# A change to a kernel

A Trainium2 kernel in raw Bass. Each change is traced through the code before it is run; then its result is given, and at the end why.

## The inputs

From the reference program:

~~~python
kernel_name = 'mk_seq_postln_d2_jaxref_r8_558f04'
~~~

The reference program's inputs, by name, type and shape:

~~~text
L0_attn_hidden_states: float32 [4, 512, 512]
L0_attn_Wq: float32 [512, 512]
L0_attn_Wk: float32 [128, 512]
L0_attn_Wv: float32 [128, 512]
L0_attn_Wo: float32 [512, 512]
L0_ffn_gate_qweight: int32 [64, 1376]
L0_ffn_gate_scales: float16 [4, 1376]
L0_ffn_gate_zeros: int32 [4, 172]
L0_ffn_up_qweight: int32 [64, 1376]
L0_ffn_up_scales: float16 [4, 1376]
L0_ffn_up_zeros: int32 [4, 172]
L0_ffn_down_qweight: int32 [172, 512]
L0_ffn_down_scales: float16 [11, 512]
L0_ffn_down_zeros: int32 [11, 64]
L1_attn_w_down: float32 [128, 512]
L1_attn_b_down: float32 [128]
L1_attn_w_up: float32 [512, 128]
L1_attn_b_up: float32 [512]
L1_attn_gate1: float32 []
L1_attn_hy_in_w: float32 [552, 128]
L1_attn_hy_conv_w: float32 [288, 1, 7]
L1_attn_hy_conv_b: float32 [288]
L1_attn_hy_dt_bias: float32 [4]
L1_attn_hy_A_log: float32 [4]
L1_attn_hy_D: float32 [4]
L1_attn_hy_fcD_w: float32 [4, 256]
L1_attn_hy_norm_w: float32 [256]
L1_attn_hy_out_w: float32 [128, 256]
L1_ffn_gate_w: int32 [512, 1792]
L1_ffn_gate_z: int32 [4, 1792]
L1_ffn_gate_s: float32 [4, 1792]
L1_ffn_up_w: int32 [512, 1792]
L1_ffn_up_z: int32 [4, 1792]
L1_ffn_up_s: float32 [4, 1792]
L1_ffn_down_w: int32 [1792, 512]
L1_ffn_down_z: int32 [14, 512]
L1_ffn_down_s: float32 [14, 512]
~~~

## The kernel

This version passes the check below. Parts that the changes do not touch are left out, as marked.

~~~python
from contextlib import ExitStack
import numpy as np
import concourse.bass as bass
from concourse import mybir
F32 = mybir.dt.float32
F16 = mybir.dt.float16
BF16 = mybir.dt.bfloat16
I32 = mybir.dt.int32
ACT = mybir.ActivationFunctionType
ALU = mybir.AluOpType
AX = mybir.AxisListType.X
P = 128
NB, S, D = 4, 512, 512
NI = S // P
NT = NB * NI
KD = D // P
NH, NKV, HD = 32, 8, 16
NREP = NH // NKV
QKV = (NH + 2 * NKV) * HD
QK = (NH + NKV) * HD
VW = 34
W_SCALE = 256.0
INTER0, INTER1 = 1376, 1792
PACK = 8
DM, DIN, DST, NHY = 128, 256, 16, 4
CONV = DIN + 2 * DST
PROJ = 2 * DIN + 2 * DST + 2 * NHY
MASKED = -1e30
EPS = 1e-5
def bcast(ap, axis, n):
    shape = list(ap.shape)
    shape.insert(axis, n)
    return ap.unsqueeze(axis).broadcast_to(shape)
class Own:
    def __init__(self, eng, sem):
        self.eng, self.sem, self.base, self.n = eng, sem, 0, 0
    def did(self, ins):
        ins.then_inc(self.sem, 1)
        self.n += 1
        return self.base + self.n
    def wait(self, mark):
        self.eng.wait_ge(self.sem, mark)
    def link(self, ins):
        self.wait(self.did(ins))
    def enter(self, i, per):
        self.start, self.per = self.base + self.n, per
        self.base, self.n = self.start + i * per, 0
    def leave(self, times):
        assert self.n == self.per, f"steps of the loop's body: {self.n}, not {self.per}"
        self.base, self.n = self.start + times * self.per, 0
class Ffn:
    def __init__(self, inter):
        self.inter = inter
        self.tiles = [(f * P, min(P, inter - f * P)) for f in range(-(-inter // P))]
        self.n = len(self.tiles)
def units_of_batch():
    out = []
    for i in range(NI):
        w = (i + 1) * P
        g = 512 // w
        out += [(i, w, h, g) for h in range(0, NH, g)]
    return out
NLD1 = 16
DVE_LOOP = 109
POOL_LOOP = 48
DVE_LOOP1 = 183
UNITS = units_of_batch()
NU = len(UNITS)
OG = 8
NOG = NH // OG
LAST = {i: max(n for n, u in enumerate(UNITS) if u[0] == i) for i in range(NI)}
OG_END = {}
# ... lines 73 to 76 left out
NGU = 2 * F0.n
H2 = S // 2
G_AT = {1 + 2 * n * 4 // 3: n for n in range(NGU)}
U_AT = {1 + (2 * n + 1) * 4 // 3: n for n in range(NGU)}
OUT6 = [(LAST[i] + 7, LAST[i] + 11) for i in range(NI)]
G_SLOT = {n: u for u, n in G_AT.items()}
GU_BANK = {}
for _u, _n in sorted(G_AT.items()):
    _busy = any(lo - 2 <= _u <= hi for lo, hi in OUT6)
    GU_BANK[_n] = 7 if _busy or GU_BANK.get(_n - 1) == 6 else 6
GU_PREV = {n: max([m for m in range(n) if GU_BANK[m] == GU_BANK[n]], default=None) for n in range(NGU)}
DOWN0 = max(U_AT) + 3
DP = 5
DOWN_AT = {DOWN0 + (DP + 1) * i + k: (i, k) for i in range(NI) for k in range(DP)}
Y_AT = {DOWN0 + (DP + 1) * i + DP: i for i in range(NI)}
FTR_AT = {DOWN0 + 8 + 5 * i: i for i in range(NI - 1)}
UEND = NU + 17
W1C = 448
CHG = [(k, c) for k in "gu" for c in range(0, INTER1, W1C)]
ND1 = 4
NC1R = len(CHG) + ND1
W1_AT = {6 + 7 * c: c for c in range(NC1R)}
HW = INTER0 // 2
CH0 = [(k, g, c, HW) for k in "gu" for g in range(KD) for c in (0, HW)] + [("d", g, 0, D) for g in range(F0.n)]
CH0_AT = {1 + 3 * c: c for c in range(len(CH0))}
F1 = Ffn(INTER1)
NG1 = 2 * F1.n
PASS_AT = (2, 18)
MIX = 34
GU1 = [0, 1] + [at + k for at in PASS_AT for k in range(1, 14)]
GU1_AT = {u: n for n, u in enumerate(GU1)}
assert len(GU1) == NG1
DP1 = 3
DOWN1 = max(GU1) + 2
DOWN1_AT = {DOWN1 + DP1 * i + k: (i, k) for i in range(NB) for k in range(DP1)}
OUT1_AT = {DOWN1 + DP1 * (i + 1): i for i in range(NB)}
UEND1 = DOWN1 + DP1 * (NB + 1) + 1
def build(nc, A):
    ctx = ExitStack()
    sems = {}
    def sem(name):
        if name not in sems:
            sems[name] = ctx.enter_context(nc.semaphore(name))
        return sems[name]
    def allocator(stack):
        return lambda name, shape, dt=F32: stack.enter_context(nc.sbuf_tensor(name, shape, dt))
    f0, f1 = Ffn(INTER0), Ffn(INTER1)
    with ctx:
        sb = allocator(ctx)
        ps = ctx.enter_context(nc.psum_tensor("ps", [P, 8, 512], F32))
        identf = sb("identf", [P, P])
        identh = sb("identh", [P, P], F16)
        identb = sb("identb", [P, P], BF16)
        mask = sb("mask", [P, P], BF16)
        neghalf = sb("neghalf", [P, 4])
        L = ExitStack()
# ... lines 133 to 140 left out
        V = lb("V", [P, NI, NKV, VW], F16)
# ... lines 142 to 159 left out
        LI = ExitStack()
# ... lines 161 to 169 left out
        LS = ExitStack()
# ... lines 171 to 192 left out
        C = ExitStack()
# ... lines 194 to 198 left out
        x3l = cb("x3l", [P, KD, S], F16)
# ... lines 200 to 202 left out
        x2a = cb("x2a", [P, NB, D])
        CX = ExitStack()
        cx = allocator(CX)
        xTb = cx("xTb", [P, KD, S])
        CX.close()
        xraw = cb("xraw", [P, NB, CONV])
        yc = cb("yc", [P, NB, CONV])
        xc = cb("xc", [P, NB, CONV])
        zg = cb("zg", [P, NB, DIN])
# ... lines 212 to 214 left out
        uT = cb("uT", [P, S])
        xmid = cb("xmid", [P, S])
        inwT = cb("inwT", [P, PROJ])
        owT = cb("owT", [P, 2, DM])
        wdT = cb("wdT", [P, KD, DM])
# ... lines 220 to 224 left out
        dtr = cb("dtr", [P, NB, 2 * NHY])
        sm = {n: cb(f"sm_{n}", [P, NB, 2 * NHY]) for n in ("v", "e", "mx", "w", "w2", "p", "dt", "da")}
        CB = cb("CB", [P, 16])
        Rf = cb("Rf", [P, 3, 3, NHY])
        Sb = cb("Sb", [P, 3, 3, NHY])
        M = cb("M", [P, NB, NB, NHY])
# ... lines 231 to 237 left out
        bdn = cb("bdn", [P, 1])
# ... lines 239 to 248 left out
        zs_dram = {k: nc.dram_tensor(f"zs_{k}", [16, INTER0], F16, kind="Internal").ap() for k in "gud"}
        x2_dram = nc.dram_tensor("x2_dram", [NT, P, D], F32, kind="Internal").ap()
        w1_dram = {k: [nc.dram_tensor(f"w1_{k}{p}", [KD, P, INTER1] if k in "gu" else [f1.n, P, D], F16, kind="Internal").ap() for p in "hl"]
                   for k in "gud"}
        w1_rows = {k: A[f"q1{k}"].rearrange("(g p) n -> g p n", p=P) for k in "gud"}
        x2_blocks = x2_dram.rearrange("(l i) p d -> i p l d", l=NB)
# ... lines 255 to 257 left out
        def w1_chunk(f, c):
            last = isinstance(f, int) and f == NB - 1
            if c < len(CHG):
                k, c0 = CHG[c]
                return k, 0 if last else f + 1, slice(c0, c0 + W1C), W1C
            return "d", ND1 * f + c - len(CHG), slice(0, D), D
        def one(ap, g, cols):
            return ap[bass.ds(g, 1), :, cols].rearrange("o p n -> (o p) n")
        NC1L = len(CHG) + f1.n - ND1 * (NB - 1)
        NC1 = NC1R * (NB - 1) + NC1L
        def gu_bank(b, n):
            return GU_BANK[n] if b is not None else 6 + n % 2
        def down_bank(b, i):
            return 7 if b is not None else 6 + i % 2
        def rows0(k, g):
            return min(P, INTER0 - g * P) if k == "d" else P
# ... lines 274 to 280 left out
        def xs_b(m):
            return bcast(xc[:, m, 0:DIN].rearrange("p (h c) -> p h c", h=NHY), 1, NB)
        def m_b(m):
            return bcast(M[:, :, m, :], 3, DIN // NHY)
        def w1_load(sp, c, k, g, cols, n):
            sp.wait_ge(sem("w1_lo"), c)
            sp.sem_inc(sem("sp_seen"), 1)
            sp.dma_start(vq[:, 0:n].bitcast(I32), one(w1_rows[k], g, cols)).then_inc(sem("ld_w1c"), 16)
            sp.dma_start(vz[:, 0:n], A[f"z1{k}"][bass.ds(g, 1), cols].rearrange("o n -> (o n)").partition_broadcast(P)).then_inc(sem("ld_w1c"), 16)
            sp.dma_start(vs[:, 0:n], A[f"s1{k}"][bass.ds(g, 1), cols].rearrange("o n -> (o n)").partition_broadcast(P)).then_inc(sem("ld_w1c"), 16)
        def w1_store(sp, c, k, g, cols, n):
            sp.wait_ge(sem("w1_lo"), c + 1)
            sp.sem_inc(sem("sp_seen"), 1)
            sp.dma_start(one(w1_dram[k][0], g, cols), vh[:, 0:n]).then_inc(sem("st_w1"), 16)
            sp.dma_start(one(w1_dram[k][1], g, cols), vl[:, 0:n]).then_inc(sem("st_w1"), 16)
        def sp_round(sp, f, last=False):
            n = NC1L if last else NC1R
            for c in range(n + 1):
                if c < n:
                    w1_load(sp, NC1R * f + c, *w1_chunk(f, c))
                if c:
                    w1_store(sp, NC1R * f + c - 1, *w1_chunk(f, c - 1))
        def load_x(sp, b):
            sp.wait_ge(sem("x1_sum"), NI * b)
            sp.sem_inc(sem("sp_seen"), 1)
            sp.dma_start(xin[:, :, :], x_rows[bass.ds(b, 1)].rearrange("o p i d -> (o p) i d")).then_inc(sem("ld_x"), 16)
        @block.sync
        def _(sp):
# ... lines 309 to 345 left out
            ld.append((owT[:, :, :], A["owT"].rearrange("(k p) n -> p k n", p=P)))
            ld.append((wdT[:, :, :], A["wdT"].rearrange("(k p) n -> p k n", p=P)))
            ld.append((wuT[:, :], A["wuT"]))
            ld.append((bup[:, :], A["bup"].partition_broadcast(P)))
# ... lines 350 to 352 left out
            for half in range(2):
                ld.append((A8[:, half * NHY:half * NHY + NHY], A["Alog"].partition_broadcast(P)))
                ld.append((dtb8[:, half * NHY:half * NHY + NHY], A["dtb"].partition_broadcast(P)))
            ld.append((D4[:, :], A["D"].partition_broadcast(P)))
            ld.append((nw[:, :], A["nw"]))
            ld.append((bdn[:, :], A["bdn"].rearrange("(p o) -> p o", o=1)))
            ld.append((al[:, 0:1], A["gate"].partition_broadcast(P)))
            assert len(ld) == NLD1
            for dst, src in ld:
                sp.dma_start(dst, src).then_inc(sem("ld_w1"), 16)
            sp.dma_start(x2a[:, :, :], x2_blocks[0]).then_inc(sem("ld_x2"), 16)
            sp.wait_ge(sem("st_w1"), 32 * NC1)
            for k in "gud":
                for part in range(2):
                    sp.dma_start(w1[k][part][:, :, :], w1_dram[k][part].rearrange("g p n -> p g n")).then_inc(sem("ld_wf"), 16)
            def results(f):
                for l in range(NB):
                    sp.wait_ge(sem("out_ready"), NB * f + l + 1)
                    sp.sem_inc(sem("sp_seen"), 1)
                    sp.dma_start(out_tiles[l, bass.ds(f, 1)].rearrange("o p d -> (o p) d"), x3r[:, l, :]).then_inc(sem("st_out"), 16)
            with sp.Fori(0, NI - 1) as f:
                sp.wait_ge(sem("x3_sum"), NB * (f + 1))
                sp.sem_inc(sem("sp_seen"), 1)
                sp.dma_start(x2a[:, :, :], x2_blocks[bass.ds(f + 1, 1)].rearrange("o p l d -> (o p) l d")).then_inc(sem("ld_x2"), 16)
                results(f)
            results(NI - 1)
            sp.wait_ge(sem("st_out"), 16 * NT)
        def w1_prep(pool, own, c, n):
            pool.wait_ge(sem("ld_w1c"), 48 * (c + 1))
            q, z, hi, lo = (t[:, 0:n] for t in (vq, vz, vh, vl))
            own.link(pool.tensor_tensor(q.bitcast(I32), q.bitcast(I32), z, ALU.subtract))
            pool.sem_inc(sem("w1_i"), 1)
            own.link(pool.tensor_scalar(q, q.bitcast(I32), W_SCALE, 0.0, ALU.mult, ALU.add))
            own.link(pool.tensor_tensor(q, q, vs[:, 0:n], ALU.mult))
            pool.sem_inc(sem("w1_i"), 1)
            pool.wait_ge(sem("st_w1"), 32 * c)
            pool.sem_inc(sem("w1_i"), 1)
            own.link(pool.tensor_scalar(hi, q, 1.0, 0.0, ALU.mult, ALU.add))
            pool.tensor_tensor(lo, q, hi, ALU.subtract).then_inc(sem("w1_lo"), 1)
        def round_pool(pool, own, b, f):
            if b is not None and f is not None:
                pool.wait_ge(sem("fxl"), NI * b)
                pool.sem_inc(sem("stk_free"), 1)
                pool.memset(stk[:, :, 0, 1, :, :], 0.0)
                pool.memset(stk[:, :, 1, 0, :, :], 0.0).then_inc(sem("stk_zero"), 1)
            for u in range(UEND):
                if f is None and u in CH0_AT:
                    k, g, c0, n = CH0[CH0_AT[u]]
                    r = rows0(k, g)
# ... lines 402 to 416 left out
                if f is not None:
# ... lines 418 to 423 left out
                    if u - 1 in Y_AT:
# ... lines 425 to 427 left out
                        pool.wait_ge(sem("x2_done"), NI * f + i + 1)
                        pool.dma_start(x2_dram[bass.ds(NI * f + i, 1)].rearrange("o p d -> (o p) d"), x1r[:, i, :]).then_inc(sem("st_x2"), 16)
        def round1_pool(pool, s, f):
            for u in range(UEND1):
# ... lines 432 to 442 left out
                if s is not None:
                    for p in range(2):
                        q, at = 2 * s + p, u - PASS_AT[p]
                        if at == 1:
                            pool.wait_ge(sem("h_raw"), q + 1)
                            for j in (1, 2, 3):
                                ins = pool.tensor_tensor(conv_t[j], xraw[:, 0:NB - j, :], bcast(convw[:, 3 - j, :], 1, NB - j), ALU.mult)
                            ins.then_inc(sem("h_taps"), 1)
                        if at == 9:
                            pool.wait_ge(sem("h_M"), q + 1)
                            for m, t in ((3, yp[:, :, :]), (2, yq)):
                                pool.tensor_tensor(t.rearrange("p l (h c) -> p l h c", h=NHY), xs_b(m), m_b(m), ALU.mult).then_inc(sem("h_yp"), 1)
                        if at == 12:
                            pool.wait_ge(sem("h_ss"), q + 1)
                            pool.sem_inc(sem("h_ss_seen"), 1)
                            pool.tensor_scalar(rs[:, :], ss[:, :], 1.0 / DIN, EPS, ALU.mult, ALU.add).then_inc(sem("h_ve"), 1)
                            pool.wait_ge(sem("h_ve"), q + 1)
                            pool.tensor_tensor(rs[:, :], rs[:, :], neghalf[:, :], ALU.pow).then_inc(sem("h_rs"), 1)
# ... lines 461 to 463 left out
        def layer1_pool(pool):
            pool.wait_ge(sem("loop_act"), 1)
            pool.wait_ge(sem("loop_dve"), 1)
            pool.wait_ge(sem("loop_pe"), 1)
            round1_pool(pool, 0, None)
            with pool.Fori(0, NI - 1) as f:
                round1_pool(pool, f + 1, f)
            round1_pool(pool, None, NI - 1)
        @block.gpsimd
        def _(pool):
            own = Own(pool, sem("own_pool"))
            own.did(pool.memset(identf[:, :], 0.0))
            own.did(pool.memset(identh[:, :], 0.0))
            own.did(pool.memset(identb[:, :], 0.0))
            own.link(pool.memset(mask[:, :], 0.0))
            for t in (identf, identh, identb):
                own.did(pool.affine_select(out=t[:, :], in_=t[:, :], compare_op=ALU.not_equal, fill=1.0, base=0,
                                           pattern=[[-1, P]], channel_multiplier=1))
            own.did(pool.affine_select(out=mask[:, :], in_=mask[:, :], compare_op=ALU.is_ge, fill=MASKED, base=0,
                                       pattern=[[-1, P]], channel_multiplier=1))
            own.did(pool.memset(neghalf[:, :], -0.5))
            own.did(pool.memset(V[:, :, :, 2 * HD + 1:VW], 0.0))
            own.did(pool.memset(stk[:, :, :, :, :, :], 0.0))
            own.link(pool.memset(V[:, :, :, 2 * HD:2 * HD + 1], 1.0))
            pool.sem_inc(sem("consts"), 1)
            round_pool(pool, own, 0, None)
            with pool.Fori(0, NB - 1) as f:
                own.enter(f, POOL_LOOP)
                round_pool(pool, own, f + 1, f)
                own.leave(NB - 1)
            round_pool(pool, own, None, NB - 1)
            pool.sem_inc(sem("loop_pool"), 1)
            layer1_pool(pool)
        def stage_act(act, b, i):
# ... lines 498 to 505 left out
            vp = ps[:, 1 + 2 * (i % 2), QK - 512:QKV - 512].rearrange("p (g c) -> p g c", g=NKV)
            act.activation(V[:, i, :, 0:HD], vp, ACT.Copy).then_inc(sem("st_hi"), 1)
            for gi in (0, 2):
                act.wait_ge(sem("str"), 4 * NI * b + 4 * i + gi + 1)
                dst = (qT if gi < 2 else kT)[:, 0:8, i * P:(i + 1) * P]
                act.activation(dst, ps[:, 4, :].bitcast(F16).rearrange("p (a n) -> p a n", a=8), ACT.Copy).then_inc(sem("ste_act"), 1)
        def projections_act(act, b):
            for i in range(NI):
                act.wait_ge(sem("xtr"), NI * b + i + 1)
                if i >= 2:
                    act.wait_ge(sem("proj"), NI * b + i - 1)
                act.activation(xT[:, i % 2, :, :].rearrange("p k n -> p (k n)"), ps[:, 6 + i % 2, :], ACT.Copy).then_inc(sem("xte"), 1)
                if i >= 1:
                    stage_act(act, b, i - 1)
            stage_act(act, b, NI - 1)
        def ffn0_input_act(act, b, i):
            act.wait_ge(sem("ftr"), NI * b + i + 1)
            act.activation(xh[:, :, i * P:(i + 1) * P], ps[:, 6, :].rearrange("p (k n) -> p k n", k=KD), ACT.Copy).then_inc(sem("fxh"), 1)
        def round_act(act, b, f):
            if b is not None:
                projections_act(act, b)
            for u in range(UEND):
# ... lines 528 to 534 left out
                if b is not None:
                    if 2 <= u <= NU + 1:
# ... lines 537 to 539 left out
                        if v >= 3:
                            act.wait_ge(sem("pv"), NU * b + v - 2)
                        act.activation(pth[:, v % 3, 0:g * w], ps[:, 2 + v % 2, 0:g * w], ACT.Copy).then_inc(sem("pth"), 1)
                    if u < NU:
                        i, w, h0, g = UNITS[u]
# ... lines 545 to 547 left out
                        for x in range(g):
                            ins = act.activation(Pe[:, u % 2, x * w:(x + 1) * w], ps[:, u % 2, x * w:(x + 1) * w], ACT.Exp,
                                                 bias=nmax[:, u % 4, x:x + 1])
                        ins.then_inc(sem("exp"), 1)
                    for i in range(NI):
                        if u == LAST[i] + 8:
                            act.wait_ge(sem("atr"), NI * b + i + 1)
                            act.activation(aT[:, :, :].rearrange("p k n -> p (k n)"), ps[:, 6, :], ACT.Copy).then_inc(sem("ate"), 1)
                    if u - 1 in FTR_AT:
                        ffn0_input_act(act, b, FTR_AT[u - 1])
                if f is not None:
                    if u - 3 in U_AT:
# ... lines 560 to 562 left out
                        act.wait_ge(sem("f0_prod"), NGU * f + n + 1)
                        act.activation(int0[0][0:r, j, half * H2:half * H2 + H2], prod[0:r, n % 2, :], ACT.Copy).then_inc(sem("f0_hi"), 1)
                    if u in Y_AT:
                        i = Y_AT[u]
                        act.wait_ge(sem("f0_down"), NI * f + i + 1)
                        if i >= 2:
                            act.wait_ge(sem("x2_sum"), NI * f + i - 1)
                        act.activation(y16[:, i % 2, :], ps[:, down_bank(b, i), :], ACT.Copy, scale=1.0 / W_SCALE).then_inc(sem("y16"), 1)
            if b is not None:
                ffn0_input_act(act, b, NI - 1)
        def round1_act(act, s, f):
            for u in range(UEND1):
                if f is not None:
                    if u - 1 in GU1_AT:
                        n = GU1_AT[u - 1]
                        act.wait_ge(sem("f1_gu"), NG1 * f + n + 1)
                        if n >= 2:
                            act.wait_ge(sem("f1_prod"), NG1 * f + n - 1)
                        act.activation(sg1[:, n % 2, :], ps[:, n % 2, 0:H2], ACT.Silu, scale=1.0 / W_SCALE).then_inc(sem("f1_sg"), 1)
                    if u - 2 in GU1_AT:
                        n = GU1_AT[u - 2]
                        j, half = divmod(n, 2)
                        act.wait_ge(sem("f1_prod"), NG1 * f + n + 1)
                        act.activation(int1[0][:, j, half * H2:half * H2 + H2], prod1[:, n % 2, :], ACT.Copy).then_inc(sem("f1_hi"), 1)
                if s is not None:
                    if u == 0:
                        for l in range(NB):
                            act.wait_ge(sem("c1_tr"), NB * s + l + 1)
                            act.activation(xTb[:, :, l * P:(l + 1) * P], ps[:, 2 + l, :].rearrange("p (k n) -> p k n", k=KD), ACT.Copy).then_inc(sem("c1_te"), 1)
                    if u == 1:
                        act.wait_ge(sem("c1_dn"), s + 1)
                        act.activation(xmid[:, :], ps[:, 6, :], ACT.Gelu, bias=bdn[:, 0:1]).then_inc(sem("xmid"), 1)
                    for p in range(2):
                        q, at = 2 * s + p, u - PASS_AT[p]
                        if at == 0:
                            act.wait_ge(sem("h_in"), q + 1)
                            act.activation(xraw[:, :, 0:DIN], ps[:, 2:2 + NB, DIN:2 * DIN], ACT.Copy)
                            bc = ps[:, 7, 0:NB * 64].rearrange("p (l c) -> p l c", l=NB)
                            act.activation(xraw[:, :, DIN:CONV], bc[:, :, 0:2 * DST], ACT.Copy)
                            act.activation(dtr[:, :, :], bc[:, :, 2 * DST:2 * DST + 2 * NHY], ACT.Copy).then_inc(sem("h_raw"), 1)
                            act.activation(zg[:, :, :], ps[:, 2:2 + NB, 0:DIN], ACT.Silu).then_inc(sem("h_z"), 1)
                        if at == 2:
                            act.wait_ge(sem("h_v"), q + 1)
                            act.activation(sm["e"][:, :, :], sm["e"][:, :, :], ACT.Exp, scale=-1.0).then_inc(sem("h_e"), 1)
                        if at == 3:
                            act.wait_ge(sem("h_conv"), q + 1)
                            act.activation(xc[:, :, :], yc[:, :, :], ACT.Silu).then_inc(sem("h_x"), 1)
                        if at == 4:
                            act.wait_ge(sem("h_adt"), q + 1)
                            act.activation(sm["da"][:, :, :], sm["da"][:, :, :], ACT.Exp).then_inc(sem("h_da"), 1)
                        if at == 12:
                            act.wait_ge(sem("h_y"), q + 1)
                            for l in range(NB):
                                ins = act.activation(ty[:, l, :], yy[:, l, :], ACT.Square, accum_out=ss[:, l:l + 1])
                            ins.then_inc(sem("h_ss"), 1)
                        if at == 14:
                            act.wait_ge(sem("h_ytr"), q + 1)
                            act.activation(yT[:, :, :], ps[:, 2:4, :], ACT.Copy).then_inc(sem("h_yT"), 1)
                    if u == MIX + 5:
                        for l in range(NB):
                            act.wait_ge(sem("x3tr"), NB * s + l + 1)
                            act.activation(x3h[:, :, l * P:(l + 1) * P], ps[:, 2 + l, :].rearrange("p (k n) -> p k n", k=KD), ACT.Copy).then_inc(sem("x3h"), 1)
        def layer1_act(act):
            act.wait_ge(sem("loop_dve"), 1)
            act.wait_ge(sem("loop_pe"), 1)
            act.wait_ge(sem("loop_pool"), 1)
            act.wait_ge(sem("ld_w1"), 16 * NLD1)
            act.wait_ge(sem("alog"), 1)
            act.activation(A8[:, :], A8[:, :], ACT.Exp)
            act.activation(al[:, 1:2], al[:, 0:1], ACT.Exp, scale=-1.0).then_inc(sem("c_exp"), 1)
            round1_act(act, 0, None)
            with act.Fori(0, NI - 1) as f:
                round1_act(act, f + 1, f)
            round1_act(act, None, NI - 1)
        @block.scalar
        def _(act):
            act.wait_ge(sem("consts"), 1)
            round_act(act, 0, None)
            with act.Fori(0, NB - 1) as f:
                round_act(act, f + 1, f)
            round_act(act, None, NB - 1)
            act.sem_inc(sem("loop_act"), 1)
            layer1_act(act)
        def layer_norm_1(dve, own, r, st, m, v, ready):
            own.link(dve.bn_stats(st[:, :], r))
            dve.sem_inc(sem("bn"), 1)
            own.link(dve.bn_aggr(m, st[:, :]))
            dve.tensor_scalar(v, m[:, 1:2], EPS, None, ALU.add).then_inc(ready, 1)
# ... lines 651 to 676 left out
        def out_bank(dve, own, b, v):
# ... lines 678 to 682 left out
            O = ps[:, 4 + n % 2, :].rearrange("p (h c) -> p h c", h=OG)
# ... lines 684 to 690 left out
        def ffn0_input_dve(dve, b, i):
            dve.wait_ge(sem("fxh"), NI * b + i + 1)
            dve.tensor_tensor(xl[:, :, i * P:(i + 1) * P], ps[:, 6, :].rearrange("p (k n) -> p k n", k=KD), xh[:, :, i * P:(i + 1) * P],
                              ALU.subtract).then_inc(sem("fxl"), 1)
        def dequant_dve(dve, own, c):
            k, g, c0, n = CH0[c]
            r = rows0(k, g)
            dve.wait_ge(sem(f"ld_pk{c % 2}"), 48 * (c // 2 + 1))
            own.link(dve.tensor_scalar(nib[0:r, c % 2, 0:n], pk[0:r, c % 2, 0:n], shift[0:r, 0:1], 15, ALU.logical_shift_right, ALU.bitwise_and))
            dve.scalar_tensor_tensor(out=w0[k][0][0:r, g, c0:c0 + n], in0=nib[0:r, c % 2, 0:n], scalar=W_SCALE,
                                     in1=zb[0:r, c % 2, 0:n], op0=ALU.mult, op1=ALU.subtract).then_inc(sem("deq_d"), 1)
        def round_dve(dve, own, b, f):
# ... lines 703 to 708 left out
            for u in range(UEND):
# ... lines 710 to 725 left out
                if b is not None and u < NU:
# ... lines 727 to 730 left out
                    dve.tensor_reduce(nmax[:, u % 4, 0:g], ps[:, u % 2, 0:g * w].rearrange("p (g w) -> p g w", g=g), AX, ALU.max,
                                      negate=True).then_inc(sem("nmax"), 1)
                if f is None and u in CH0_AT:
                    dequant_dve(dve, own, CH0_AT[u])
# ... lines 735 to 771 left out
        def hydra_dve(dve, own, s, p, at):
# ... lines 773 to 776 left out
            if at == 1:
                dve.wait_ge(sem("h_raw"), q + 1)
                own.link(dve.tensor_tensor(v, dtr[:, :, :], bcast(dtb8[:, :], 1, NB), ALU.add))
                own.did(dve.tensor_scalar(mx, v, 0.0, None, ALU.max))
# ... lines 781 to 839 left out
            if at == 11:
# ... lines 841 to 843 left out
                own.link(dve.tensor_tensor(yy[:, :, :], yy[:, :, :], yq, ALU.add))
                dve.wait_ge(sem("h_z"), q + 1)
                own.link(dve.tensor_tensor(yy[:, :, :], yy[:, :, :], zg[:, :, :], ALU.mult))
                dve.sem_inc(sem("h_y"), 1)
# ... lines 848 to 856 left out
                dve.sem_inc(sem("h_done"), 1)
        def round1_dve(dve, own, s, f):
            if f is not None:
                own.link(dve.tensor_copy(x3r[:, :, :], x3[:, :, :]))
            for u in range(UEND1):
# ... lines 862 to 882 left out
                if s is not None:
# ... lines 884 to 889 left out
                    for l in range(NB):
# ... lines 891 to 893 left out
                            dve.sem_inc(sem("x3_sum"), 1)
# ... lines 895 to 900 left out
                        if u == MIX + 5:
                            dve.wait_ge(sem("x3h"), NB * s + l + 1)
                            dve.tensor_tensor(x3l[:, :, l * P:(l + 1) * P], ps[:, 2 + l, :].rearrange("p (k n) -> p k n", k=KD),
                                              x3h[:, :, l * P:(l + 1) * P], ALU.subtract).then_inc(sem("x3l"), 1)
            if f is not None:
                dve.wait_ge(sem("st_out"), 16 * NB * (f + 1))
# ... lines 907 to 929 left out
        def _(dve):
            own = Own(dve, sem("own_dve"))
            for n, k in enumerate("gud"):
                G, N8 = (KD, INTER0 // PACK) if k in "gu" else (f0.n, D // PACK)
                dve.wait_ge(sem("ld_zk"), 16 * (n + 1))
                z8 = zi[0:G, 0:N8 * PACK].rearrange("g (n j) -> g n j", j=PACK)
                for j in range(PACK):
                    m = own.did(dve.tensor_scalar(z8[:, :, j], zk[0:G, 0:N8], 4 * j, 15, ALU.logical_shift_right, ALU.bitwise_and))
                own.wait(m)
                dve.sem_inc(sem("zk_done"), 1)
                if n:
                    dve.wait_ge(sem("st_zs"), 16 * n)
                dve.tensor_scalar(zs[0:G, 0:N8 * PACK], zi[0:G, 0:N8 * PACK], W_SCALE, W_SCALE, ALU.mult, ALU.add).then_inc(sem("zs_done"), 1)
                dve.wait_ge(sem("zs_done"), n + 1)
            dve.wait_ge(sem("ld_shift"), 16)
            dve.wait_ge(sem("ld_wa"), 64)
            dve.wait_ge(sem("consts"), 1)
            round_dve(dve, own, 0, None)
            with dve.Fori(0, NB - 1) as f:
                own.enter(f, DVE_LOOP)
                round_dve(dve, own, f + 1, f)
                own.leave(NB - 1)
            round_dve(dve, own, None, NB - 1)
            dve.sem_inc(sem("loop_dve"), 1)
            layer1_dve(dve, own)
# ... lines 955 to 973 left out
            def xtr(i):
                for k in range(KD):
                    ins = pe.transpose(ps[:, 6 + i % 2, k * P:(k + 1) * P], xin[:, i, k * P:(k + 1) * P], identf[:, :])
                ins.then_inc(sem("xtr"), 1)
# ... lines 978 to 997 left out
        def ffn0_input_pe(pe, b, i):
            pe.wait_ge(sem("x1"), NI * b + i + 1)
            pe.wait_ge(sem("x1_sum"), NI * b + max(i, NI - 2) + 1)
            if i:
                pe.wait_ge(sem("fxl"), NI * b + i)
            for k in range(KD):
                ins = pe.transpose(ps[:, 6, k * P:(k + 1) * P], x1[:, i, k * P:(k + 1) * P], identf[:, :])
            ins.then_inc(sem("ftr"), 1)
# ... lines 1006 to 1025 left out
        def ffn0_down_pe(pe, b, f, i, piece):
            ahead = 1 if b is not None else 2
            if piece == 0:
                if i == 0:
                    pe.wait_ge(sem("f0_lo"), NGU * (f + 1))
                    pe.wait_ge(sem("f0_prod"), NGU * (f + 1))
                if i >= ahead:
                    pe.wait_ge(sem("y16"), NI * f + i - ahead + 1)
            steps = [(j, r, pi, pw) for j, (_, r) in enumerate(f0.tiles) for pi, pw in ((0, 0), (0, 1), (1, 0))]
            each = -(-len(steps) // DP)
            for at in range(piece * each, min(len(steps), piece * each + each)):
                j, r, pi, pw = steps[at]
                ins = pe.matmul(ps[:, down_bank(b, i), :], int0[pi][0:r, j, i * P:(i + 1) * P], w0["d"][pw][0:r, j, :],
                                start=(at == 0), stop=(at == len(steps) - 1))
            if piece == DP - 1:
                ins.then_inc(sem("f0_down"), 1)
        def round_pe(pe, b, f):
# ... lines 1043 to 1048 left out
            for u in range(UEND):
                if b is not None:
# ... lines 1051 to 1085 left out
                    for i in range(NI):
                        if u == LAST[i] + 7:
                            pe.wait_ge(sem("attn"), NI * b + i + 1)
                            if f is not None:
                                pe.wait_ge(sem("f0_prod"), NGU * f + 1 + max(n for n in range(NGU) if GU_BANK[n] == 6 and G_SLOT[n] < u))
                            if i == NI - 1:
                                pe.wait_ge(sem("fxl"), NI * b + i)
                            elif i:
                                pe.wait_ge(sem("x1_sum"), NI * b + i)
                            for k in range(KD):
                                ins = pe.transpose(ps[:, 6, k * P:(k + 1) * P], attn[:, i % 2, k * P:(k + 1) * P], identf[:, :])
                            ins.then_inc(sem("atr"), 1)
                        if u == LAST[i] + 9:
# ... lines 1099 to 1104 left out
                if f is not None:
                    if u in G_AT:
                        ffn0_gate_up_pe(pe, b, f, G_AT[u], "g")
                    if u in U_AT:
                        ffn0_gate_up_pe(pe, b, f, U_AT[u], "u")
                    if u in DOWN_AT:
                        ffn0_down_pe(pe, b, f, *DOWN_AT[u])
            if b is not None:
                ffn0_input_pe(pe, b, NI - 1)
        def round1_pe(pe, s, f):
            if f is not None:
                pe.wait_ge(sem("x3l"), NB * (f + 1))
            steps = [(j, pi, pw) for j in range(f1.n) for pi, pw in ((0, 0), (0, 1), (1, 0))]
            for u in range(UEND1):
                if s is not None:
                    if u == 0:
                        pe.wait_ge(sem("ld_x2"), 16 * (s + 1))
                        for l in range(NB):
                            for k in range(KD):
                                ins = pe.transpose(ps[:, 2 + l, k * P:(k + 1) * P], x2a[:, l, k * P:(k + 1) * P], identf[:, :])
                            ins.then_inc(sem("c1_tr"), 1)
                    if u == 1:
                        pe.wait_ge(sem("c1_te"), NB * (s + 1))
                        for k in range(KD):
                            ins = pe.matmul(ps[:, 6, :], wdT[:, k, :], xTb[:, k, :], start=(k == 0), stop=(k == KD - 1))
                        ins.then_inc(sem("c1_dn"), 1)
                    for p in range(2):
                        q, at = 2 * s + p, u - PASS_AT[p]
                        if at == 0:
                            if p == 0:
                                pe.wait_ge(sem("xmid"), s + 1)
                            else:
                                pe.wait_ge(sem("h_done"), q)
                            for l in range(NB):
                                lhs = (xmid, uT)[p][:, l * P:(l + 1) * P]
                                pe.matmul(ps[:, 2 + l, :], lhs, inwT[:, 0:512], start=True, stop=True)
                                ins = pe.matmul(ps[:, 7, l * 64:l * 64 + PROJ - 512], lhs, inwT[:, 512:PROJ], start=True, stop=True)
                            ins.then_inc(sem("h_in"), 1)
                        if at == 14:
                            pe.wait_ge(sem("h_yn"), q + 1)
                            for k in range(2):
                                for l in range(NB):
                                    ins = pe.transpose(ps[:, 2 + k, l * P:(l + 1) * P], yy[:, l, k * P:(k + 1) * P], identf[:, :])
                            ins.then_inc(sem("h_ytr"), 1)
                        if at == 15:
                            pe.wait_ge(sem("h_yT"), q + 1)
                            for k in range(2):
                                ins = pe.matmul(ps[:, 4, :], owT[:, k, :], yT[:, k, :], start=(k == 0), stop=(k == 1))
                            ins.then_inc(sem("h_out"), 1)
                    if u == MIX + 1:
                        pe.wait_ge(sem("hT"), s + 1)
                        for l in range(NB):
                            pe.matmul(ps[:, 2 + l, :], uT[:, l * P:(l + 1) * P], wuT[:, :], start=True, stop=True).then_inc(sem("up"), 1)
                    if u == MIX + 5:
                        for l in range(NB):
                            pe.wait_ge(sem("x3"), NB * s + l + 1)
                            for k in range(KD):
                                ins = pe.transpose(ps[:, 2 + l, k * P:(k + 1) * P], x3[:, l, k * P:(k + 1) * P], identf[:, :])
                            ins.then_inc(sem("x3tr"), 1)
                if f is not None:
# ... lines 1165 to 1177 left out
                    if u in DOWN1_AT:
                        i, piece = DOWN1_AT[u]
                        if piece == 0:
                            if i < 2:
                                pe.wait_ge(sem("f1_lo"), NG1 * (f + 1))
                            else:
                                pe.wait_ge(sem("ob_sum"), NB * f + i - 1)
                        each = len(steps) // DP1
# ... lines 1186 to 1189 left out
                        if piece == DP1 - 1:
                            ins.then_inc(sem("f1_down"), 1)
            if f is not None:
                pe.wait_ge(sem("ob_sum"), NB * (f + 1))
        def layer1_pe(pe):
            pe.wait_ge(sem("ld_w1"), 16 * NLD1)
            pe.wait_ge(sem("loop_act"), 1)
            pe.wait_ge(sem("loop_dve"), 1)
            pe.wait_ge(sem("c_small"), 1)
            round1_pe(pe, 0, None)
            pe.wait_ge(sem("ld_wf"), 16 * 6)
            with pe.Fori(0, NI - 1) as f:
                round1_pe(pe, f + 1, f)
            round1_pe(pe, None, NI - 1)
        @block.tensor
        def _(pe):
            pe.wait_ge(sem("consts"), 1)
            pe.wait_ge(sem("ld_wa"), 64)
            round_pe(pe, 0, None)
            pe.wait_ge(sem("w0_ready"), 1)
            with pe.Fori(0, NB - 1) as f:
                round_pe(pe, f + 1, f)
            round_pe(pe, None, NB - 1)
            pe.sem_inc(sem("loop_pe"), 1)
            layer1_pe(pe)
def rope_tables():
    inv = (1.0 / 10000.0 ** (np.arange(0, HD, 2, dtype=np.float32) / HD)).astype(np.float32)
    f = np.arange(S, dtype=np.float32)[:, None] * inv[None, :]
    c, s = np.cos(f), np.sin(f)
    return np.repeat(c, 2, axis=1), np.stack([-s, s], axis=-1).reshape(S, HD)
def kernel(**inputs):
    import concourse.bacc as _bacc
    from concourse.bass_utils import run_bass_kernel_spmd as _run
    a = {k: np.asarray(v) for k, v in inputs.items()}
    cos, sin = rope_tables()
# ... lines 1225 to 1245 left out
    A = {k[3:]: nc.dram_tensor(k, v.shape, mybir.dt.from_np(v.dtype), kind="ExternalInput").ap() for k, v in data.items()}
    A["out"] = nc.dram_tensor("out", (NB, S, D), F32, kind="ExternalOutput").ap()
# ... lines 1248 to 1250 left out
~~~

## The check

Each version is built for the chip and then run in the instruction-level simulator with its race detector on. The run must end, and the outputs must be finite and agree with the reference within bounds. A version can fail by a data race, a semaphore race, a deadlock, NaN or inf, wrong values, a read of memory that it has not written, or a refusal by the build. The simulator fills memory that was never written with NaN and refuses most reads of bytes that still belong to an earlier tile. The race detector takes semaphore waits and drains, with what follows from them, as order. Queue order serves between TensorE's matmuls and transposes, except in the row-tile case below; on another engine it does not order a compute instruction's write after an earlier compute instruction's read, whatever the distance. It also counts as data races, when nothing orders them, two engines on one PSUM bank and 32-partition quadrant, reads included; two matmuls from different row tiles of one tiling mode into one bank and quadrant; and two Pool instructions in which different Q7 cores both read or both write the same 16 partitions, the cores being counted from each operand's start partition. A wait on an engine's compute instruction covers its earlier compute instructions. Most reads of SBUF or PSUM bytes last written under another tensor's name are refused, padding included.

## Change 1, to the kernel above

~~~diff
--- before.py
+++ after.py
@@ -101,9 +101,10 @@
 CH0_AT = {1 + 3 * c: c for c in range(len(CH0))}
 F1 = Ffn(INTER1)
 NG1 = 2 * F1.n
-PASS_AT = (2, 18)
-MIX = 34
-GU1 = [0, 1] + [at + k for at in PASS_AT for k in range(1, 14)]
+PASS_AT = (0, 16)
+MIX = 32
+HEAD = MIX + 6
+GU1 = [0] + [PASS_AT[0] + k for k in range(1, 14)] + [15] + [PASS_AT[1] + k for k in range(1, 14)]
 GU1_AT = {u: n for n, u in enumerate(GU1)}
 assert len(GU1) == NG1
 DP1 = 3
@@ -570,7 +571,24 @@
                         act.activation(y16[:, i % 2, :], ps[:, down_bank(b, i), :], ACT.Copy, scale=1.0 / W_SCALE).then_inc(sem("y16"), 1)
             if b is not None:
                 ffn0_input_act(act, b, NI - 1)
-        def round1_act(act, s, f):
+        def ssm_input_act(act, q):
+            act.wait_ge(sem("h_in"), q + 1)
+            act.activation(xraw[:, :, 0:DIN], ps[:, 2:2 + NB, DIN:2 * DIN], ACT.Copy)
+            bc = ps[:, 7, 0:NB * 64].rearrange("p (l c) -> p l c", l=NB)
+            act.activation(xraw[:, :, DIN:CONV], bc[:, :, 0:2 * DST], ACT.Copy)
+            act.activation(dtr[:, :, :], bc[:, :, 2 * DST:2 * DST + 2 * NHY], ACT.Copy).then_inc(sem("h_raw"), 1)
+            act.activation(zg[:, :, :], ps[:, 2:2 + NB, 0:DIN], ACT.Silu).then_inc(sem("h_z"), 1)
+        def adapter_input_act(act, s, at):
+            if at == 0:
+                for l in range(NB):
+                    act.wait_ge(sem("c1_tr"), NB * s + l + 1)
+                    act.activation(xTb[:, :, l * P:(l + 1) * P], ps[:, 2 + l, :].rearrange("p (k n) -> p k n", k=KD), ACT.Copy).then_inc(sem("c1_te"), 1)
+            if at == 1:
+                act.wait_ge(sem("c1_dn"), s + 1)
+                act.activation(xmid[:, :], ps[:, 6, :], ACT.Gelu, bias=bdn[:, 0:1]).then_inc(sem("xmid"), 1)
+            if at == 2:
+                ssm_input_act(act, 2 * s)
+        def round1_act(act, s, f, more):
             for u in range(UEND1):
                 if f is not None:
                     if u - 1 in GU1_AT:
@@ -585,22 +603,12 @@
                         act.wait_ge(sem("f1_prod"), NG1 * f + n + 1)
                         act.activation(int1[0][:, j, half * H2:half * H2 + H2], prod1[:, n % 2, :], ACT.Copy).then_inc(sem("f1_hi"), 1)
                 if s is not None:
-                    if u == 0:
-                        for l in range(NB):
-                            act.wait_ge(sem("c1_tr"), NB * s + l + 1)
-                            act.activation(xTb[:, :, l * P:(l + 1) * P], ps[:, 2 + l, :].rearrange("p (k n) -> p k n", k=KD), ACT.Copy).then_inc(sem("c1_te"), 1)
-                    if u == 1:
-                        act.wait_ge(sem("c1_dn"), s + 1)
-                        act.activation(xmid[:, :], ps[:, 6, :], ACT.Gelu, bias=bdn[:, 0:1]).then_inc(sem("xmid"), 1)
+                    if more:
+                        adapter_input_act(act, s + 1, u - HEAD)
                     for p in range(2):
                         q, at = 2 * s + p, u - PASS_AT[p]
-                        if at == 0:
-                            act.wait_ge(sem("h_in"), q + 1)
-                            act.activation(xraw[:, :, 0:DIN], ps[:, 2:2 + NB, DIN:2 * DIN], ACT.Copy)
-                            bc = ps[:, 7, 0:NB * 64].rearrange("p (l c) -> p l c", l=NB)
-                            act.activation(xraw[:, :, DIN:CONV], bc[:, :, 0:2 * DST], ACT.Copy)
-                            act.activation(dtr[:, :, :], bc[:, :, 2 * DST:2 * DST + 2 * NHY], ACT.Copy).then_inc(sem("h_raw"), 1)
-                            act.activation(zg[:, :, :], ps[:, 2:2 + NB, 0:DIN], ACT.Silu).then_inc(sem("h_z"), 1)
+                        if at == 0 and p:
+                            ssm_input_act(act, q)
                         if at == 2:
                             act.wait_ge(sem("h_v"), q + 1)
                             act.activation(sm["e"][:, :, :], sm["e"][:, :, :], ACT.Exp, scale=-1.0).then_inc(sem("h_e"), 1)
@@ -630,10 +638,13 @@
             act.wait_ge(sem("alog"), 1)
             act.activation(A8[:, :], A8[:, :], ACT.Exp)
             act.activation(al[:, 1:2], al[:, 0:1], ACT.Exp, scale=-1.0).then_inc(sem("c_exp"), 1)
-            round1_act(act, 0, None)
-            with act.Fori(0, NI - 1) as f:
-                round1_act(act, f + 1, f)
-            round1_act(act, None, NI - 1)
+            for at in range(3):
+                adapter_input_act(act, 0, at)
+            round1_act(act, 0, None, True)
+            with act.Fori(0, NI - 2) as f:
+                round1_act(act, f + 1, f, True)
+            round1_act(act, NI - 1, NI - 2, False)
+            round1_act(act, None, NI - 1, False)
         @block.scalar
         def _(act):
             act.wait_ge(sem("consts"), 1)
@@ -1111,35 +1122,42 @@
                         ffn0_down_pe(pe, b, f, *DOWN_AT[u])
             if b is not None:
                 ffn0_input_pe(pe, b, NI - 1)
-        def round1_pe(pe, s, f):
+        def ssm_input_pe(pe, u_):
+            for l in range(NB):
+                lhs = u_[:, l * P:(l + 1) * P]
+                pe.matmul(ps[:, 2 + l, :], lhs, inwT[:, 0:512], start=True, stop=True)
+                ins = pe.matmul(ps[:, 7, l * 64:l * 64 + PROJ - 512], lhs, inwT[:, 512:PROJ], start=True, stop=True)
+            ins.then_inc(sem("h_in"), 1)
+        def adapter_input_pe(pe, s, at, first):
+            if at == 0:
+                pe.wait_ge(sem("ld_x2"), 16 * (s + 1))
+                if not first:
+                    pe.wait_ge(sem("x3l"), NB * s)
+                for l in range(NB):
+                    for k in range(KD):
+                        ins = pe.transpose(ps[:, 2 + l, k * P:(k + 1) * P], x2a[:, l, k * P:(k + 1) * P], identf[:, :])
+                    ins.then_inc(sem("c1_tr"), 1)
+            if at == 1:
+                pe.wait_ge(sem("c1_te"), NB * (s + 1))
+                for k in range(KD):
+                    ins = pe.matmul(ps[:, 6, :], wdT[:, k, :], xTb[:, k, :], start=(k == 0), stop=(k == KD - 1))
+                ins.then_inc(sem("c1_dn"), 1)
+            if at == 2:
+                pe.wait_ge(sem("xmid"), s + 1)
+                ssm_input_pe(pe, xmid)
+        def round1_pe(pe, s, f, more):
             if f is not None:
                 pe.wait_ge(sem("x3l"), NB * (f + 1))
             steps = [(j, pi, pw) for j in range(f1.n) for pi, pw in ((0, 0), (0, 1), (1, 0))]
             for u in range(UEND1):
                 if s is not None:
-                    if u == 0:
-                        pe.wait_ge(sem("ld_x2"), 16 * (s + 1))
-                        for l in range(NB):
-                            for k in range(KD):
-                                ins = pe.transpose(ps[:, 2 + l, k * P:(k + 1) * P], x2a[:, l, k * P:(k + 1) * P], identf[:, :])
-                            ins.then_inc(sem("c1_tr"), 1)
-                    if u == 1:
-                        pe.wait_ge(sem("c1_te"), NB * (s + 1))
-                        for k in range(KD):
-                            ins = pe.matmul(ps[:, 6, :], wdT[:, k, :], xTb[:, k, :], start=(k == 0), stop=(k == KD - 1))
-                        ins.then_inc(sem("c1_dn"), 1)
+                    if more:
+                        adapter_input_pe(pe, s + 1, u - HEAD, False)
                     for p in range(2):
                         q, at = 2 * s + p, u - PASS_AT[p]
-                        if at == 0:
-                            if p == 0:
-                                pe.wait_ge(sem("xmid"), s + 1)
-                            else:
-                                pe.wait_ge(sem("h_done"), q)
-                            for l in range(NB):
-                                lhs = (xmid, uT)[p][:, l * P:(l + 1) * P]
-                                pe.matmul(ps[:, 2 + l, :], lhs, inwT[:, 0:512], start=True, stop=True)
-                                ins = pe.matmul(ps[:, 7, l * 64:l * 64 + PROJ - 512], lhs, inwT[:, 512:PROJ], start=True, stop=True)
-                            ins.then_inc(sem("h_in"), 1)
+                        if at == 0 and p:
+                            pe.wait_ge(sem("h_done"), q)
+                            ssm_input_pe(pe, uT)
                         if at == 14:
                             pe.wait_ge(sem("h_yn"), q + 1)
                             for k in range(2):
@@ -1196,11 +1214,14 @@
             pe.wait_ge(sem("loop_act"), 1)
             pe.wait_ge(sem("loop_dve"), 1)
             pe.wait_ge(sem("c_small"), 1)
-            round1_pe(pe, 0, None)
+            for at in range(3):
+                adapter_input_pe(pe, 0, at, True)
+            round1_pe(pe, 0, None, True)
             pe.wait_ge(sem("ld_wf"), 16 * 6)
-            with pe.Fori(0, NI - 1) as f:
-                round1_pe(pe, f + 1, f)
-            round1_pe(pe, None, NI - 1)
+            with pe.Fori(0, NI - 2) as f:
+                round1_pe(pe, f + 1, f, True)
+            round1_pe(pe, NI - 1, NI - 2, False)
+            round1_pe(pe, None, NI - 1, False)
         @block.tensor
         def _(pe):
             pe.wait_ge(sem("consts"), 1)
~~~

### Trace

1. Diff inventory, in order.
   - Constants: PASS_AT becomes (0, 16), MIX 32, new HEAD 38, and GU1 is rebuilt.
   - ACT: the adapter head (xTb, xmid, first-pass xraw/dtr/zg; banks 2-5, 6, 7; c1_tr, c1_te, c1_dn, xmid, h_in, h_raw, h_z) moves into `adapter_input_act`, called for `s + 1` at `u - HEAD`.
   - ACT driver: prologue of three steps, Fori over NI - 2, then two peeled rounds.
   - PE: the same move into `adapter_input_pe`, with waits on ld_x2 and x3l; second pass uses `ssm_input_pe(pe, uT)`.
   - PE driver: same peeling.
   - SP, Pool and DVE have no hunks.

2. Constants. NG1 = 2·14 = 28; the new GU1 has 1 + 13 + 1 + 13 = 28 entries, so the assert holds. max(GU1) = 29, DOWN1 = 31, and DOWN1_AT covers 31..42: i=0 at 31-33, i=1 at 34-36, i=2 at 37-39, i=3 at 40-42. UEND1 = 31 + 15 + 1 = 47. HEAD steps fall at u = 38, 39, 40, all inside the loop.

3. Counts of head calls. Prologue makes s=0; round (0, None) makes s=1; the Fori with f=0,1 runs rounds (1,0) and (2,1), making s=2 and s=3; round (3,2) makes none. Four heads for four groups on both engines, so the increments of c1_tr, c1_te, c1_dn, xmid and the h_* semaphores keep their totals.

4. Do the early writes to banks 2-5 collide with DVE or ACT? At u = MIX + 5 = 37, PE transposes x3 into banks 2-5, ACT reads for x3h, and DVE reads for x3l. At u = 38 PE executes `pe.wait_ge(sem("x3l"), NB * s)` with the passed s+1, that is, the current group's four x3l increments. DVE waits on x3h before each, so both readers are covered. First-pass matmuls into 2-5 and 7 wait on xmid, which ACT raises after its reads of banks 2-5 for xTb and after its earlier bank-7 reads. These banks are ordered.

5. xTb was allocated under CX and released, so it overlaps xraw and part of yc. Can ACT's u = 38 write hit live readers? c1_tr follows x3l, which DVE raises after the convolution and y work; Pool's tap reads of xraw feed that DVE work through h_taps (the consuming DVE lines are left out). ACT's later xraw write waits on h_in, after PE read xTb. Nothing printed breaks this.

6. Is x2a for group s+1 there when PE asks? The wait is `pe.wait_ge(sem("ld_x2"), 16 * (s + 1))` with the passed index. Only SP feeds it: one load before its loop, then in iteration f `sp.wait_ge(sem("x3_sum"), NB * (f + 1))`, the load of block f+1, then `results(f)`. So the third load (ld_x2 = 48) sits in program order behind all of `results(0)`.

7. First trip, round (0, None). At u = 38 PE needs ld_x2 ≥ 32. SP iteration f=0 needs x3_sum ≥ 4, raised in this round, and no results precede it. The load arrives, and the head for s=1 completes.

8. Second trip, round (1, 0). At u = 38 PE calls `adapter_input_pe(pe, 2, 0, False)`, needing ld_x2 ≥ 48. SP issued load 1 and entered `results(0)`, which waits `out_ready` for 1, 2, 3, 4 in turn. Those are the four output blocks of f=0, and that feed-forward runs in this very round.

9. Can out_ready reach 4 while PE stands at u = 38? In round1_pe the `if s is not None` part precedes the `if f is not None` part, so PE blocks before issuing the u = 38 down piece. By then i=0 and i=1 are finished (u = 33, 36), and i=2 has only piece 0 (u = 37). `if piece == DP1 - 1: ins.then_inc(sem("f1_down"), 1)` therefore has fired twice. Blocks 2 and 3 have no completed product. The DVE lines raising out_ready are left out, but SP stores x3r as the final output for each l, and OUT1_AT places the four outputs at 34, 37, 40, 43, directly after each block's down pieces. Outputs 3 and 4 need products PE has not issued.

10. The ring: PE at u = 38 waits for ld_x2 = 48; SP can issue that load only after out_ready = 4; blocks 2 and 3 need PE's down pieces at u = 38..42, which lie behind the wait on the same queue. Does another engine issue the load? `ld_x2` is raised on the printed side only by SP's initial load and its Fori, and SP has no hunk. In the older code the same wait stood at the next round's u = 0, after all down pieces, so the SP order was harmless there. Here the ring closes.

11. Remaining places. ACT blocks at u = 38 on c1_tr for s=2, a consequence of the same stop. The peeled last rounds would wait on nothing new. Operands are unchanged in shape and engine, so no build rule is touched by the move.

12. Weighing: bank and buffer reuse looks ordered on printed lines, with hidden DVE lines the only gap. The PE-SP ring at round (1, 0) does not depend on timing: SP's order and PE's order fix it on every schedule. The forecast is a hang in the first loop iteration of layer 1.

Verdict before the run: it deadlocks (chance of passing: 3 in 100).

### Result

The version deadlocked.

~~~text
DeadlockException: Deadlock detected!
simulate(): machine quiescent with 8 timeline(s) still parked — deadlock:
  Core 0: DVE waits for PE, PE waits for SP, SP waits for DVE.
  The program has branches, so an instruction said to be still to come may never run.
  Core 0: DVE is stuck at I-8102 (TensorScalarPtr, kernel.py:885): f1_down (Sem217) is 2 and must be >= 3. PE I-14691 (Matmult, kernel.py:1206) adds 1 on each pass of its loop, and PE is stuck in that loop at I-14788; 11 more instructions would add to it.
  Core 0: PE is stuck at I-14788 (RegisterAlu, just before kernel.py:1138): ld_x2 (Sem122) is 32 and must be >= 48. SP I-690 (DMACopy, kernel.py:377) adds 16 on each pass of its loop, and SP is stuck in that loop at I-714.
  Core 0: SP is stuck at I-714 (EventSemaphore, just before kernel.py:373): out_ready (Sem125) is 2 and must be >= 3. DVE I-8040 (EventSemaphore, just before kernel.py:910) adds 1 on each pass of its loop, and DVE is stuck in that loop at I-8102; 7 more instructions would add to it.
  Core 0: PL is stuck at I-1870 (TensorTensor, kernel.py:443): ve4 (Sem152) is 2 and must be >= 3. DVE I-7968 (TensorScalarPtr, kernel.py:661) adds 1 on each pass of its loop, and DVE is stuck in that loop at I-8102; 7 more instructions would add to it.
  Core 0: ACT is stuck at I-4055 (Activation, kernel.py:585): c1_tr (Sem178) is 8 and must be >= 9. PE I-14793 (Matmult, kernel.py:1138) would add 1, but comes 4 instructions after 
~~~

## Trying a fix

Step 10 found this ring: PE's ld_x2 is 32 against 48, SP's out_ready 2 against 3, DVE's f1_down 2 against 3. The message is cut in ACT's line. The repair must issue block f+2's load before results(f); reordering SP keeps PE's early head.

~~~diff
--- before.py
+++ after.py
@@ -372,9 +372,13 @@
                     sp.sem_inc(sem("sp_seen"), 1)
                     sp.dma_start(out_tiles[l, bass.ds(f, 1)].rearrange("o p d -> (o p) d"), x3r[:, l, :]).then_inc(sem("st_out"), 16)
-            with sp.Fori(0, NI - 1) as f:
-                sp.wait_ge(sem("x3_sum"), NB * (f + 1))
+            sp.wait_ge(sem("x3_sum"), NB)
+            sp.sem_inc(sem("sp_seen"), 1)
+            sp.dma_start(x2a[:, :, :], x2_blocks[1]).then_inc(sem("ld_x2"), 16)
+            with sp.Fori(0, NI - 2) as f:
+                sp.wait_ge(sem("x3_sum"), NB * (f + 2))
                 sp.sem_inc(sem("sp_seen"), 1)
-                sp.dma_start(x2a[:, :, :], x2_blocks[bass.ds(f + 1, 1)].rearrange("o p l d -> (o p) l d")).then_inc(sem("ld_x2"), 16)
+                sp.dma_start(x2a[:, :, :], x2_blocks[bass.ds(f + 2, 1)].rearrange("o p l d -> (o p) l d")).then_inc(sem("ld_x2"), 16)
                 results(f)
+            results(NI - 2)
             results(NI - 1)
             sp.wait_ge(sem("st_out"), 16 * NT)
~~~

Four loads and four result groups remain, and each load still waits for the previous block's four x3_sum increments, likely the last reads of x2a. In round (1, 0) x3_sum can reach 8 without any store, so the third load no longer needs out_ready. The remaining risk is bank 6: the early c1_dn matmul would collide if the left-out down lines use that bank. The printed lines do not settle this. Chance of passing: 77 in 100.

The patched version passed the check.

The pass confirms that the ring is gone and that the doubted bank 6 causes no reported fault; the patched version was not run on a chip. The patch cures the fault and keeps the whole early head. The stores of `results(f)` now stand behind the wait for x3_sum of round f + 1. That x3_sum follows the last reads of x2a was a guess at left-out DVE lines. The try's "must" is too strong: a head placed behind the last down piece (u = 42) would also take PE's wait out of the ring, but it would give up the early head.

## Why change 1 failed

The deciding rule comes from the code and the message: a queue stops at an unmet wait, and nothing behind that wait can help to meet it. Before the change, the ld_x2 wait stood at u = 0 of the next round, behind all of the down pieces, so SP could finish its stores first. The Trainium skill's page "Debugging Trainium Hangs" names an unsatisfiable set of semaphore waits as a cause of hangs, so a chip would hang too (not run).

The trace in hindsight. The forecast was right, by the true cause. Steps 6 to 10 decided it, and they hold. Recounted, GU1 has 28 entries, DOWN1 is 31 and UEND1 is 47.

Step 9 rested on left-out DVE lines for where out_ready is raised; the message bears it out, since it names DVE as the engine that raises it. Step 12 is false where it calls hidden DVE lines the only gap: the PE lines that name the bank of layer 1's down matmuls are left out too, and the early head writes banks 6 and 7 among those matmuls. Step 4 does not look at bank 6, and for bank 7 its "ordered" rests on those lines as well. Steps 4 and 5 leaned on left-out DVE lines for the reuse of banks 2-5 and of xTb over the released space. The patched version keeps those moves and passes, so that doubt is settled for the check; on a chip it is not run.

To carry over. When a consumer's wait is hoisted into an earlier round, follow the queue that feeds it and check that the feeding DMA is not queued behind waits for work the consumer issues only after its hoisted wait.
